# A change to a kernel

A Trainium2 kernel in raw Bass. Each change is traced through the code before it is run; then its result is given, and at the end why.

## The inputs

The reference program's inputs, by name, type and shape:

~~~text
x: float32 [64, 128, 512]
cond_512: float32 [64, 256]
L0_cond_k_aff_w: float32 [512, 256]
L0_cond_k_aff_b: float32 [512]
L0_cond_k_w: float32 [512, 512]
L0_cond_k_b: float32 [512]
L0_cond_o_aff_w: float32 [512, 256]
L0_cond_o_aff_b: float32 [512]
L0_cond_o_w: float32 [512, 512]
L0_cond_o_b: float32 [512]
L1_cond_W_dec: float32 [256, 15390]
L1_cond_b_dec: float32 [15390]
L1_cond_V: float32 [30, 512]
~~~

## The kernel

This version passes the check below. Parts that the changes do not touch are left out, as marked.

~~~python
import concourse.bass as bass
from concourse import mybir
from contextlib import ExitStack
def cond_resid_kernel(
    nc: bass.Bass,
    x: bass.AP,
    cond: bass.AP,
    k_aff_w: bass.AP,
    k_aff_b: bass.AP,
    k_w: bass.AP,
    k_b: bass.AP,
    o_aff_w: bass.AP,
    o_aff_b: bass.AP,
    o_w: bass.AP,
    o_b: bass.AP,
    W_dec: bass.AP,
    b_dec: bass.AP,
    V: bass.AP,
    out: bass.AP,
):
    f32 = mybir.dt.float32
    f32r = mybir.dt.float32r
    bf16 = mybir.dt.bfloat16
    ALU = mybir.AluOpType
    ACT = mybir.ActivationFunctionType
    AX = mybir.AxisListType
    B, N, F = x.shape
    S = cond.shape[1]
    K = V.shape[0]
    H = 16
    D = F // H
    P = 128
    Q = 4
    T = B // Q
    KT = F // P
    ST = S // P
    TOK = Q * N
    GG = N // 8
    E = 2 * H
    DQ = 2
    KP = 32
    SCALE = float(D) ** -0.5
    EPS = 1e-8
    BIG = 1e30
    COLS = H * N
    SK, DK, SO, DO = range(4)
    NPAR = 4 * KT * Q
    ctx = ExitStack()
    with ctx:
        def sb(name, shape, dt=f32):
            return ctx.enter_context(nc.sbuf_tensor(name, shape, dt))
        def sem(name):
            return ctx.enter_context(nc.semaphore(name))
        arena = sb("arena", [P, 8192 + 6 * 2048 + 2048 + 3 * 2048])
        at = [0]
        def cut(n):
            at[0] += n
            return arena[:, at[0] - n:at[0]]
        blockdiag = cut(8192)
        x1t = cut(2048)
        aq = cut(2048)
        an = cut(2048)
        pr = cut(2048)
        vt = cut(2048)
        yb = cut(2048)
        xtok = cut(2048)
        xtb = cut(6144)
        bd = blockdiag.rearrange("p (c m) -> p c m", c=Q)
        bd_scores = blockdiag.rearrange("p (q c e g) -> p q c e g", q=Q, c=4, e=E)
        bd_probs = blockdiag.rearrange("p (c g q e) -> p c g q e", c=Q, g=GG, q=Q)
        kn_v = x1t.rearrange("p (m q n) -> p m q n", m=KT, q=Q)
        kq_v = aq.rearrange("p (e c g) -> p e c g", e=E, c=4)
        kq_s = aq.rearrange("p (m k n) -> p m k n", m=KT, k=4)
        v_v = vt.rearrange("p (g q d) -> p g q d", g=GG, q=Q)
        aq_v = aq.rearrange("p (e c g) -> p e c g", e=E, c=4)
        aq_s = aq.rearrange("p (m k n) -> p m k n", m=KT, k=4)
        an_v = an.rearrange("p (m q n) -> p m q n", m=KT, q=Q)
        x1_v = x1t.rearrange("p (m q n) -> p m q n", m=KT, q=Q)
        yb_v = yb.rearrange("p (q f) -> p q f", q=Q)
        xtok_v = xtok.rearrange("p (q f) -> p q f", q=Q)
        xtb_v = xtb.rearrange("p (s m q n) -> p s m q n", s=3, m=KT, q=Q)
        hi = sb("hi", [P, KT, TOK], f32r)
        lo = sb("lo", [P, KT, TOK], f32r)
        w_hi = [sb(f"w_hi{n}", [P, KT, F], f32r) for n in range(2)]
        w_lo = [sb(f"w_lo{n}", [P, KT, F], f32r) for n in range(2)]
        md = sb("md", [P, GG * Q, 32], f32r)
        rmax = sb("rmax", [P, GG * Q])
        par = sb("par", [P, T, NPAR])
        pst = sb("pst", [P, 3, NPAR])
        ubias = sb("ubias", [P, T])
        ub_st = sb("ub_st", [P, 3])
# ... lines 92 to 95 left out
        v_lo = sb("v_lo", [P, Q, F], f32r)
        kp = sb("kp", [P, 4, E, GG])
        ident = sb("ident", [P, P])
        eye32 = sb("eye32", [P, 32])
        ones_bd = sb("ones_bd", [P, P])
        neg_bd = sb("neg_bd", [P, P], f32r)
        mask_l = sb("mask_l", [2, P], bf16)
        mask_r = sb("mask_r", [2, TOK], bf16)
        aff_b = sb("aff_b", [P, 2, KT])
# ... lines 105 to 119 left out
        CI = 8
        CH = P // CI
        CC = CI * K
        NC = 4
        wc = [arena[:, 12288 + 4 * CC * n:12288 + 4 * CC * (n + 1)].rearrange("p (m h c) -> p m h c", m=ST, h=2)
              for n in range(NC)]
        u_raw = xtb[:, 2048:2048 + P * K]
        us = [a.rearrange("p (t q k) -> p t q k", t=T, q=Q)
              for a in (vt, yb, an, pr)]
        u_dram = nc.dram_tensor("u_scratch", [T, P, KT, Q, KP], f32)
        Gp = ctx.enter_context(nc.psum_tensor("Gp", [P, 4, TOK], f32))
        Wp = ctx.enter_context(nc.psum_tensor("Wp", [P, 4, TOK], f32))
        def g_bank(j):
            return Gp[:, j, :]
        def w_bank(j):
            return Wp[:, j, :]
# ... lines 136 to 138 left out
        ld_wc = [sem(f"ld_wc{n}") for n in range(NC)]
        st_u = [sem("st_u0"), sem("st_u1")]
        made_ident, made_masks, padded = sem("made_ident"), sem("made_masks"), sem("padded")
        cst = sem("cst")
        cst_part = sem("cst_part")
        zeroed = sem("zeroed")
        pe_ct, act_ct = sem("pe_ct"), sem("act_ct")
        pe_aff, act_aff = sem("pe_aff"), sem("act_aff")
        pe_sty, dve_sty, act_sty = sem("pe_sty"), sem("dve_sty"), sem("act_sty")
        pe_w, act_whi, act_wsq, dve_wlo = sem("pe_w"), sem("act_whi"), sem("act_wsq"), sem("dve_wlo")
        pe_dem, dve_dem, pool_style = sem("pe_dem"), sem("dve_dem"), sem("pool_style")
        dve_sum, act_root, dve_newton = sem("dve_sum"), sem("act_root"), sem("dve_newton")
        act_ln, act_rec, dve_zlo = sem("act_ln"), sem("act_rec"), sem("dve_zlo")
        act_vhi, dve_vlo = sem("act_vhi"), sem("dve_vlo")
        pe_ul, act_ul = sem("pe_ul"), sem("act_ul")
        pe_u, act_u, pe_ut, dve_u, dve_pad, dve_clear = (
# ... lines 155 to 157 left out
        k0_moved = sem("k0_moved")
        k_moved, a_moved = sem("k_moved"), sem("a_moved")
        stored = [sem(f"stored{b}") for b in range(Q)]
        pe_t, pe_q, pe_s, pe_m, pe_d, pe_v, pe_pv, pe_o, pe_z, pe_y, pe_x = (
            sem(n) for n in ("pe_t", "pe_q", "pe_s", "pe_m", "pe_d", "pe_v", "pe_pv", "pe_o", "pe_z", "pe_y", "pe_x"))
        pe_hilo = sem("pe_hilo")
        act_hi, act_xtb, act_k, act_v, act_exp, act_aq, act_ahi, act_z, act_y, act_bp = (
            sem(n) for n in ("act_hi", "act_xtb", "act_k", "act_v", "act_exp", "act_aq", "act_ahi", "act_z", "act_y", "act_bp"))
        dve_lo, dve_max, dve_div, dve_bp, dve_bs, dve_alo, dve_x1, dve_out, dve_kp = (
            sem(n) for n in ("dve_lo", "dve_max", "dve_div", "dve_bp", "dve_bs", "dve_alo", "dve_x1", "dve_out", "dve_kp"))
        pool_md, pool_par, pool_ub = sem("pool_md"), sem("pool_par"), sem("pool_ub")
        def steps(eng, body):
            for t in (0, 1):
                body(t, t % 3, True, True, t >= 1)
            with eng.Fori(0, (T - 4) // 3) as triple:
                for n in range(2, 5):
                    body(3 * triple + n, n % 3, True, True, True)
            for t in (T - 2, T - 1, T):
                body(t, t % 3, t < T - 1, t < T, True)
        def later(t):
            return type(t) is not int or t >= 2
        block = ctx.enter_context(nc.Block())
        @block.sync
        def _(sp):
# ... lines 182 to 184 left out
            for w, a in enumerate((k_aff_b, o_aff_b)):
                sp.dma_start(aff_b[:, w, :], a.rearrange("(t p) -> p t", p=P),
                             allow_slow_non_contiguous=True).then_inc(ld_small, 16)
            for w, a in enumerate((k_w, o_w)):
                sp.dma_start(w_in[w], a.rearrange("(t p) i -> p t i", p=P)).then_inc(ld_w[w], 16)
            for w, a in enumerate((k_b, o_b)):
                sp.dma_start(bias[:, w, :], a.rearrange("(t p) -> p t", p=P),
                             allow_slow_non_contiguous=True).then_inc(ld_bias, 16)
            for n in range(2 * CH):
                pair, ch = n // CH, n % CH
# ... lines 195 to 209 left out
            def body(t, r, nxt, cur, prev):
                static = type(t) is int
                at_once = (lambda v: v) if static else sp.to_reg
                t_of_next, k_of_next = at_once(4 * (t + 2)), at_once(4 * (t + 2))
                aq_made, tiles_before = at_once(4 * (t + 1)), at_once(4 * t)
                a_moves, steps_before = at_once(256 * t), at_once(t)
                outs = [at_once(4 * (t - 1) + b + 1) for b in range(Q)]
                if nxt:
                    if not static or t < T - 2:
                        sp.wait_ge(pe_t, t_of_next)
                        sp.dma_start(xtok_v, x[bass.ds(Q * (t + 2), Q)].rearrange("q n f -> n q f")).then_inc(x_in, 16)
                    sp.wait_ge(act_k, k_of_next)
                    if prev:
                        sp.wait_ge(a_moved, a_moves)
                    for k in range(4):
                        for q in range(Q):
                            sp.dma_start(kq_s[D * q:D * (q + 1), :, k, :], kn_v[D * k:D * (k + 1), :, q, :])\
                              .then_inc(k_moved, 16)
                if cur:
                    sp.wait_ge(act_aq, aq_made)
                    if prev:
                        sp.wait_ge(act_ahi, tiles_before)
                        sp.wait_ge(dve_alo, tiles_before)
                    for k in range(4):
                        for q in range(Q):
                            sp.dma_start(an_v[D * k:D * (k + 1), :, q, :], aq_s[D * q:D * (q + 1), :, k, :])\
                              .then_inc(a_moved, 16)
                    if prev:
                        sp.wait_ge(pe_z, steps_before)
                    sp.dma_start(ust[:, :, :, :], u_dram[t]).then_inc(u_in, 16)
                if prev:
                    for b in range(Q):
                        sp.wait_ge(dve_out, outs[b])
                        sp.dma_start(out[Q * (t - 1) + b], yb_v[:, b, :]).then_inc(stored[b], 16)
# ... lines 244 to 247 left out
        def _(pool):
            pool.memset(ident[:, :], 0.0).then_inc(cst_part, 1)
            pool.wait_ge(cst_part, 1)
            pool.affine_select(out=ident[:, :], in_=ident[:, :], compare_op=ALU.not_equal, fill=1.0, base=0,
                               pattern=[[-1, P]], channel_multiplier=1).then_inc(made_ident, 1)
# ... lines 253 to 269 left out
            pool.tensor_copy(pst[:, 0, KT * Q:2 * KT * Q], par[:, 0, KT * Q:2 * KT * Q]).then_inc(pool_style, 1)
            pool.wait_ge(dve_dem, 2)
            pool.tensor_copy(pst[:, 0, 2 * KT * Q:NPAR], par[:, 0, 2 * KT * Q:NPAR]).then_inc(pool_par, 1)
            pool.memset(ones_bd[:, :], 0.0).then_inc(cst_part, 1)
            pool.memset(neg_bd[:, :].bitcast(f32), 0.0).then_inc(cst_part, 1)
            pool.memset(mask_l[:, :], 0.0).then_inc(cst_part, 1)
            pool.memset(mask_r[:, :], -BIG).then_inc(cst_part, 1)
            pool.wait_ge(cst_part, 5)
            for m, fill in ((mask_l, 1.0), (mask_r, 0.0)):
                v = m[:, :].rearrange("k (a e) -> k a e", e=2)
                pool.affine_select(out=v, in_=v, compare_op=ALU.not_equal, fill=fill, base=0,
                                   pattern=[[0, v.shape[1]], [-1, 2]], channel_multiplier=1).then_inc(made_masks, 1)
            for q in range(Q):
                r = slice(32 * q, 32 * (q + 1))
                pool.memset(ones_bd[r, r], 1.0).then_inc(cst, 1)
                pool.memset(neg_bd[r, r].bitcast(f32), -1.0).then_inc(cst, 1)
                pool.tensor_copy(eye32[r, :], ident[r, r]).then_inc(cst, 1)
            pool.wait_ge(cst, 12)
            pool.wait_ge(act_k, 4)
            for k in range(4):
                for q in range(Q):
                    pool.dma_start(kq_s[D * q:D * (q + 1), :, k, :], kn_v[D * k:D * (k + 1), :, q, :])\
                        .then_inc(k0_moved, 16)
            pool.wait_ge(act_ul, 1)
            def body(t, r, nxt, cur, prev):
                if nxt:
                    if later(t):
                        pool.wait_ge(dve_x1, 4 * (t - 1))
                    pool.tensor_copy(pst[:, (r + 1) % 3, :],
                                     par[:, bass.ds(t + 1, 1), :].rearrange("p a n -> p (a n)")).then_inc(pool_par, 1)
                if cur:
                    if later(t):
                        pool.wait_ge(dve_zlo, t - 1)
                    pool.tensor_copy(ub_st[:, r:r + 1], ubias[:, bass.ds(t, 1)]).then_inc(pool_ub, 1)
                    for j in range(4):
                        pool.wait_ge(dve_max, 4 * t + j + 1)
                        if prev:
                            pool.wait_ge(pe_m, 4 * (t - 1) + j + 1)
                        c = slice(16 * j, 16 * (j + 1))
                        pool.tensor_tensor(md[:, c, :], rmax[:, c].unsqueeze(2).to_broadcast([P, 16, 32]),
                                           eye32[:, :].unsqueeze(1).to_broadcast([P, 16, 32]), ALU.mult)\
                            .then_inc(pool_md, 1)
            steps(pool, body)
        @block.tensor
        def _(pe):
# ... lines 315 to 334 left out
            def u_chunk(n):
                pe.wait_ge(ld_wc[n % NC], 32 * (n // NC + 1))
                if n >= 2:
                    pe.wait_ge(act_u, n - 1)
                for m in range(ST):
                    for h in range(2):
                        last = pe.matmul(w_bank(2 + n % 2)[B * h:B * (h + 1), 0:CC], ct[:, m, :], wc[n % NC][:, m, h, :],
                                         start=(m == 0), stop=(m == ST - 1))
                last.then_inc(pe_u, 1)
            def transpose_u(pair):
                pe.wait_ge(act_u, CH * (pair + 1))
                for n in range(8):
                    if pair or n >= 4:
                        pe.wait_ge(dve_u, 2 * (8 * pair + n - 3))
                    else:
                        pe.wait_ge(act_k, n + 1)
                    for k in range(4 * n, min(4 * n + 4, K)):
                        last = pe.transpose(g_bank(n % 4)[:, (k % 4) * P:(k % 4 + 1) * P],
                                            u_raw.rearrange("p (i k) -> p i k", k=K)[:, :, k], ident[:, :])
                    last.then_inc(pe_ut, 1)
            def demodulation(w, o):
                if o == 0:
                    pe.wait_ge(act_wsq, 4 * (w + 1))
                    pe.wait_ge(dve_sty, 2)
                for i in range(KT):
                    last = pe.matmul(w_bank(w)[:, o * B:(o + 1) * B], w_sq[w][:, i, o * P:(o + 1) * P],
                                     sty2[:, w, i, :], start=(i == 0), stop=(i == KT - 1))
                if o == KT - 1:
                    last.then_inc(pe_dem, 1)
# ... lines 364 to 403 left out
            for m in range(KT):
                def bank_free(m):
                    pe.wait_ge(dve_lo, m + 1)
                def part_ready(i):
                    if m == 0:
                        pe.wait_ge(act_hi, i + 1)
                        pe.wait_ge(dve_lo, i + 1)
                project(0, (m,), g_bank, pe_q, bank_free, part_ready, pe_hilo if m == 3 else None)
            for n in range(12, CH):
# ... lines 413 to 423 left out
                u_chunk(n)
            transpose_u(1)
            pe.wait_ge(made_masks, 2)
            pe.wait_ge(cst, 12)
            def body(t, r, nxt, cur, prev):
                def second_layer_left(bank):
                    pe.wait_ge(act_y, 4 * (t - 2) + bank + 1)
                if nxt:
                    pe.wait_ge(x_in, 16 * (t + 2))
                    for i in range(KT):
# ... lines 434 to 440 left out
                        for q in range(Q):
                            last = pe.transpose(w_bank(i)[:, q * N:(q + 1) * N], xtok_v[:, q, i * P:(i + 1) * P],
                                                ident[:, :])
                        last.then_inc(pe_t, 1)
                if cur:
                    pe.wait_ge(dve_kp, t + 1)
                    pe.wait_ge(dve_bs, t + 1)
                    for j in range(4):
                        if later(t):
                            pe.wait_ge(dve_out, 4 * (t - 2) + j + 1)
                        elif prev:
                            pe.wait_ge(act_aq, 4 * (t - 1) + j + 1)
# ... lines 453 to 456 left out
                        for g in range(4 * j, 4 * j + 4):
                            for c in range(4):
                                last = pe.matmul(g_bank(j)[32 * c:32 * (c + 1), (g % 4) * P:(g % 4 + 1) * P],
                                                 kp[:, c, :, g], bd_scores[:, :, c, :, g],
                                                 start=False, stop=False, skip_group_check=True)
                        last.then_inc(pe_s, 1)
                    for j in range(4):
                        if nxt:
                            pe.wait_ge(act_xtb, 4 * (t + 1) + j + 1)
                            pe.wait_ge(dve_lo, 4 * (t + 1) + j + 1)
                        else:
                            second_layer_left(j)
                        for g in range(4 * j, 4 * j + 4):
                            last = pe.transpose(w_bank(j)[:, (g % 4) * P:(g % 4 + 1) * P],
                                                kp[:, :, :, g].rearrange("p c e -> p (c e)"), ident[:, :])
                        last.then_inc(pe_v, 1)
                def k_projection(*tiles):
                    def bank_free(m):
                        pe.wait_ge(act_v, 4 * t + m + 1)
                    def part_ready(i):
                        if 0 in tiles:
                            pe.wait_ge(act_hi, 4 * (t + 1) + i + 1)
                            pe.wait_ge(dve_lo, 4 * (t + 1) + i + 1)
                    project(0, tiles, w_bank, pe_q, bank_free, part_ready, pe_hilo if 3 in tiles else None)
                if nxt:
                    k_projection(0)
                    k_projection(1)
                if cur:
                    for j in range(4):
                        pe.wait_ge(pool_md, 4 * t + j + 1)
                        pe.matmul(g_bank(j), neg_bd[:, :], md[:, 16 * j:16 * (j + 1), :].rearrange("p a e -> p (a e)"),
                                  start=False, stop=True, skip_group_check=True).then_inc(pe_m, 1)
                if nxt:
                    k_projection(2)
                    k_projection(3)
                if cur:
                    for j in range(4):
                        pe.wait_ge(act_exp, 4 * t + j + 1)
                        pe.matmul(g_bank(j), ones_bd[:, :], pr[:, 512 * j:512 * (j + 1)], start=True, stop=True)\
                            .then_inc(pe_d, 1)
                if prev:
                    def bank_free(m):
                        if nxt:
                            pe.wait_ge(act_k, 4 * (t + 1) + m + 1)
                        elif cur:
                            pe.wait_ge(act_v, 4 * t + m + 1)
                        else:
                            second_layer_left(m)
                    def part_ready(i):
                        pe.wait_ge(act_ahi, 4 * (t - 1) + i + 1)
                        pe.wait_ge(dve_alo, 4 * (t - 1) + i + 1)
                    for tiles in ((0, 1), (2,), (3,)):
                        project(1, tiles, w_bank, pe_o, bank_free, part_ready)
                if cur:
                    pe.wait_ge(act_v, 4 * (t + 1))
                    for j in range(4):
                        if j % 2 == 0:
                            pe.wait_ge(dve_bp, 2 * t + j // 2 + 1)
                            pe.wait_ge(act_bp, 2 * t + j // 2 + 1)
                        for g in range(4 * j, 4 * j + 4):
                            for q in range(Q):
                                last = pe.matmul(g_bank(j)[32 * q:32 * (q + 1), (g % 4) * P:(g % 4 + 1) * P],
                                                 v_v[:, g, q, :], bd_probs[:, :, g, q, :], start=True, stop=True)
                        last.then_inc(pe_pv, 1)
                if prev:
                    pe.wait_ge(dve_x1, 4 * t)
# ... lines 523 to 543 left out
        def _(act):
# ... lines 545 to 557 left out
            def raw_u(n):
                ch = n % CH
                act.wait_ge(pe_u, n + 1)
                if n == CH:
                    act.wait_ge(pe_ut, 8)
                act.activation(u_raw[:, ch * CC:(ch + 1) * CC], w_bank(2 + n % 2)[:, 0:CC], ACT.Copy)\
                    .then_inc(act_u, 1)
# ... lines 565 to 611 left out
            for n in range(CH, 2 * CH):
                raw_u(n)
            def factor(r, kind, i, q):
                n = (kind * KT + i) * Q + q
                return pst[:, r, n:n + 1]
            def body(t, r, nxt, cur, prev):
                if nxt:
                    act.wait_ge(pool_par, t + 2)
                    if later(t):
                        act.wait_ge(pe_o, 4 * (t - 1))
                        act.wait_ge(dve_x1, 4 * (t - 1))
                    else:
                        act.wait_ge(pe_q, 4 * (t + 1))
                    for i in range(KT):
                        act.wait_ge(pe_t, 4 * (t + 1) + i + 1)
                        for q in range(Q):
                            last = act.activation(hi[:, i, q * N:(q + 1) * N], w_bank(i)[:, q * N:(q + 1) * N],
# ... lines 629 to 632 left out
                if cur:
                    if prev:
                        act.wait_ge(pe_pv, 4 * t)
                    else:
                        for pair in range(2):
                            act.wait_ge(st_u[pair], 32)
                    for j in range(4):
                        act.wait_ge(pe_v, 4 * t + j + 1)
                        act.activation(vt[:, 512 * j:512 * (j + 1)], w_bank(j), ACT.Copy).then_inc(act_v, 1)
                def k_out(m):
                    act.wait_ge(pe_q, 4 * (t + 1) + m + 1)
                    for q in range(Q):
                        last = act.activation(kn_v[:, m, q, :], w_bank(m)[:, q * N:(q + 1) * N], ACT.Identity,
                                              bias=bias[:, 0, m:m + 1], scale=factor((r + 1) % 3, DK, m, q))
                    last.then_inc(act_k, 1)
                if nxt:
                    if cur:
                        if prev:
                            act.wait_ge(k_moved, 256 * t)
                        else:
                            act.wait_ge(k0_moved, 256)
                    if later(t):
                        act.wait_ge(pe_x, 4 * (t - 1))
                    k_out(0)
                    k_out(1)
                if cur:
                    if prev:
                        act.wait_ge(dve_bp, 2 * t)
                        act.wait_ge(act_bp, 2 * t)
                    for j in range(4):
                        act.wait_ge(pe_m, 4 * t + j + 1)
                        act.activation(pr[:, 512 * j:512 * (j + 1)], g_bank(j), ACT.Exp, scale=SCALE)\
                            .then_inc(act_exp, 1)
                def attended_hi(i):
                    if i == 0:
                        act.wait_ge(a_moved, 256 * t)
                    if not nxt:
                        act.wait_ge(pe_o, 4 * (t - 1))
                    elif i < KT - 1:
                        act.wait_ge(pe_hilo, 3 * (t + 1) + i + 1)
                    for q in range(Q):
                        last = act.activation(hi[:, i, q * N:(q + 1) * N], an_v[:, i, q, :], ACT.Copy,
                                              scale=factor((r + 2) % 3, SO, i, q))
                    last.then_inc(act_ahi, 1)
                if nxt:
                    k_out(2)
                if prev:
                    attended_hi(0)
                if nxt:
                    k_out(3)
                if prev:
                    for i in range(1, KT):
                        attended_hi(i)
                if cur:
                    for h in range(2):
                        for j in (2 * h, 2 * h + 1):
                            act.wait_ge(pe_d, 4 * t + j + 1)
                            act.activation(g_bank(j), g_bank(j), ACT.Ln).then_inc(act_ln, 1)
                        for j in (2 * h, 2 * h + 1):
                            act.wait_ge(act_ln, 4 * t + j + 1)
                            act.activation(g_bank(j), g_bank(j), ACT.Exp, scale=-1.0).then_inc(act_rec, 1)
                    for h in range(2):
                        act.wait_ge(dve_div, 4 * t + 2 * h + 2)
                        c = slice(1024 * h, 1024 * (h + 1))
                        for q in range(DQ, Q):
                            p = slice(32 * q, 32 * (q + 1))
                            last = act.activation(bd[p, q, c], pr[p, c], ACT.Copy)
                        last.then_inc(act_bp, 1)
                    if nxt:
                        act.wait_ge(dve_kp, t + 2)
                    if prev:
                        act.wait_ge(a_moved, 256 * t)
                    for j in range(4):
                        act.wait_ge(pe_pv, 4 * t + j + 1)
                        act.activation(aq_v[:, :, :, 4 * j:4 * (j + 1)],
                                       g_bank(j).rearrange("p (g c e) -> p e c g", g=4, c=4), ACT.Copy)\
                            .then_inc(act_aq, 1)
                if prev:
                    act.wait_ge(pe_z, t)
                    act.wait_ge(pool_ub, t)
                    if later(t):
                        act.wait_ge(pe_y, 4 * (t - 1))
                    act.activation(z_hi[:, :], w_bank(0)[:, 0:N], ACT.Identity,
                                   bias=ub_st[:, (r + 2) % 3:(r + 2) % 3 + 1]).then_inc(act_z, 1)
                    for b in range(Q):
                        act.wait_ge(pe_y, 4 * (t - 1) + b + 1)
                        if later(t):
                            act.wait_ge(stored[b], 16 * (t - 1))
                        act.activation(yb_v[:, b, :], w_bank(b), ACT.Copy).then_inc(act_y, 1)
            steps(act, body)
        @block.vector
        def _(dve):
# ... lines 725 to 740 left out
            def add_eps(w):
                dve.wait_ge(pe_dem, w + 1)
                dve.tensor_scalar(dem[:, w, :], w_bank(w)[:, 0:KT * B], EPS, None, ALU.add).then_inc(dve_sum, 1)
# ... lines 744 to 759 left out
            def u_with_bias(pair):
                for n in range(8):
                    ks = min(4, K - 4 * n)
                    dve.wait_ge(pe_ut, 8 * pair + n + 1)
                    for h in range(2):
                        dve.tensor_tensor(us[2 * pair + h][:, :, :, 4 * n:4 * n + ks].rearrange("p t q k -> p (t q) k"),
                                          g_bank(n % 4)[:, 0:ks * P].rearrange("p (k h b) -> p h b k", h=2, b=B)[:, h],
                                          bdec[:, 2 * pair + h, 4 * n:4 * n + ks].unsqueeze(1).to_broadcast([P, B, ks]),
                                          ALU.add).then_inc(dve_u, 1)
# ... lines 769 to 795 left out
            for q in range(Q):
                p = slice(32 * q, 32 * (q + 1))
                last = dve.tensor_copy(bd[p, q, :], spare[p, :])
            last.then_inc(dve_bs, 1)
            dve.wait_ge(pe_u, 2 * CH)
            for n in range(2, 4):
                dve.memset(us[n][:, :, :, K:KP], 0.0).then_inc(dve_pad, 1)
            dve.wait_ge(dve_pad, 5)
            u_with_bias(1)
            def factor(r, kind, i, q):
                n = (kind * KT + i) * Q + q
                return pst[:, r, n:n + 1]
            def body(t, r, nxt, cur, prev):
                if nxt:
                    dve.wait_ge(pool_par, t + 2)
                    for i in range(KT):
                        dve.wait_ge(act_xtb, 4 * (t + 1) + i + 1)
                        for q in range(Q):
                            c = slice(q * N, (q + 1) * N)
                            last = dve.scalar_tensor_tensor(out=lo[:, i, c], in0=w_bank(i)[:, c],
                                                            scalar=factor((r + 1) % 3, SK, i, q),
                                                            in1=hi[:, i, c].bitcast(f32),
                                                            op0=ALU.mult, op1=ALU.subtract)
                        last.then_inc(dve_lo, 1)
                if cur:
                    if prev:
                        dve.wait_ge(pool_md, 4 * t)
                    for j in range(4):
                        dve.wait_ge(pe_s, 4 * t + j + 1)
                        dve.tensor_reduce(rmax[:, 16 * j:16 * (j + 1)],
                                          g_bank(j).rearrange("p (a e) -> p a e", e=32), axis=AX.X, op=ALU.max)\
                            .then_inc(dve_max, 1)
                if prev:
                    for i in range(KT):
                        dve.wait_ge(act_ahi, 4 * (t - 1) + i + 1)
                        for q in range(Q):
                            c = slice(q * N, (q + 1) * N)
                            last = dve.scalar_tensor_tensor(out=lo[:, i, c], in0=an_v[:, i, q, :],
                                                            scalar=factor((r + 2) % 3, SO, i, q),
                                                            in1=hi[:, i, c].bitcast(f32),
                                                            op0=ALU.mult, op1=ALU.subtract)
                        last.then_inc(dve_alo, 1)
                if cur:
                    for h in range(2):
                        for j in (2 * h, 2 * h + 1):
                            dve.wait_ge(act_rec, 4 * t + j + 1)
                            c = slice(512 * j, 512 * (j + 1))
                            dve.tensor_tensor(pr[:, c], pr[:, c], g_bank(j), ALU.mult).then_inc(dve_div, 1)
                        dve.wait_ge(dve_div, 4 * t + 2 * h + 2)
                        c = slice(1024 * h, 1024 * (h + 1))
                        for q in range(DQ):
                            p = slice(32 * q, 32 * (q + 1))
                            last = dve.tensor_copy(bd[p, q, c], pr[p, c])
                        last.then_inc(dve_bp, 1)
                if prev:
                    if not nxt:
                        dve.wait_ge(pe_x, 4 * (t - 1))
                    if nxt:
                        dve.wait_ge(k_moved, 256 * (t + 1))
                    for m in range(4):
                        dve.wait_ge(pe_o, 4 * (t - 1) + m + 1)
                        for q in range(Q):
                            last = dve.scalar_tensor_tensor(out=x1_v[:, m, q, :], in0=w_bank(m)[:, q * N:(q + 1) * N],
                                                            scalar=factor((r + 2) % 3, DO, m, q),
                                                            in1=xtb_v[:, (r + 2) % 3, m, q, :],
                                                            op0=ALU.mult, op1=ALU.add)
                        last.then_inc(dve_x1, 1)
                if nxt:
                    dve.wait_ge(k_moved, 256 * (t + 1))
                    dve.wait_ge(pe_v, 4 * (t + 1))
                    dve.tensor_copy(kp[:, :, :, :].rearrange("p c e g -> p e c g"), kq_v).then_inc(dve_kp, 1)
                if prev:
                    dve.wait_ge(act_z, t)
                    dve.scalar_tensor_tensor(out=z_lo[:, :], in0=w_bank(0)[:, 0:N],
                                             scalar=ub_st[:, (r + 2) % 3:(r + 2) % 3 + 1],
                                             in1=z_hi[:, :].bitcast(f32), op0=ALU.add, op1=ALU.subtract)\
                        .then_inc(dve_zlo, 1)
                if nxt:
                    dve.wait_ge(pe_pv, 4 * (t + 1))
                    dve.wait_ge(dve_kp, t + 2)
                    for q in range(Q):
                        p = slice(32 * q, 32 * (q + 1))
# ... lines 878 to 885 left out
_INS = ['x', 'cond_512', 'L0_cond_k_aff_w', 'L0_cond_k_aff_b', 'L0_cond_k_w', 'L0_cond_k_b', 'L0_cond_o_aff_w',
        'L0_cond_o_aff_b', 'L0_cond_o_w', 'L0_cond_o_b', 'L1_cond_W_dec', 'L1_cond_b_dec', 'L1_cond_V']
def kernel(**inputs):
# ... lines 889 to 894 left out
    for name in _INS:
        a = _np.ascontiguousarray(inputs[name])
        arrays[f"in_{name}_dram"] = a
        args.append(nc.dram_tensor(f"in_{name}_dram", a.shape, _mybir.dt.from_np(a.dtype), kind="ExternalInput").ap())
    shape = inputs['x'].shape
    args.append(nc.dram_tensor("out_0_dram", shape, _mybir.dt.float32, kind="ExternalOutput").ap())
# ... lines 901 to 904 left out
~~~

## The check

Each version is built for the chip and then run in the instruction-level simulator with its race detector on. The run must end, and the outputs must be finite and agree with the reference within bounds. A version can fail by a data race, a semaphore race, a deadlock, NaN or inf, wrong values, a read of memory that it has not written, or a refusal by the build. The simulator fills memory that was never written with NaN and refuses most reads of bytes that still belong to an earlier tile.

## Change 1, to the kernel above

~~~diff
--- before.py
+++ after.py
@@ -51,7 +51,7 @@
             return ctx.enter_context(nc.sbuf_tensor(name, shape, dt))
         def sem(name):
             return ctx.enter_context(nc.semaphore(name))
-        arena = sb("arena", [P, 8192 + 6 * 2048 + 2048 + 3 * 2048])
+        arena = sb("arena", [P, 8192 + 7 * 2048 + 2048 + 3 * 2048])
         at = [0]
         def cut(n):
             at[0] += n
@@ -64,17 +64,19 @@
         vt = cut(2048)
         yb = cut(2048)
         xtok = cut(2048)
+        kn = cut(2048)
         xtb = cut(6144)
         bd = blockdiag.rearrange("p (c m) -> p c m", c=Q)
         bd_scores = blockdiag.rearrange("p (q c e g) -> p q c e g", q=Q, c=4, e=E)
         bd_probs = blockdiag.rearrange("p (c g q e) -> p c g q e", c=Q, g=GG, q=Q)
-        kn_v = x1t.rearrange("p (m q n) -> p m q n", m=KT, q=Q)
+        kn_v = kn.rearrange("p (m q n) -> p m q n", m=KT, q=Q)
         kq_v = aq.rearrange("p (e c g) -> p e c g", e=E, c=4)
         kq_s = aq.rearrange("p (m k n) -> p m k n", m=KT, k=4)
         v_v = vt.rearrange("p (g q d) -> p g q d", g=GG, q=Q)
         aq_v = aq.rearrange("p (e c g) -> p e c g", e=E, c=4)
         aq_s = aq.rearrange("p (m k n) -> p m k n", m=KT, k=4)
         an_v = an.rearrange("p (m q n) -> p m q n", m=KT, q=Q)
+        turned = x1t
         x1_v = x1t.rearrange("p (m q n) -> p m q n", m=KT, q=Q)
         yb_v = yb.rearrange("p (q f) -> p q f", q=Q)
         xtok_v = xtok.rearrange("p (q f) -> p q f", q=Q)
@@ -83,8 +85,9 @@
         lo = sb("lo", [P, KT, TOK], f32r)
         w_hi = [sb(f"w_hi{n}", [P, KT, F], f32r) for n in range(2)]
         w_lo = [sb(f"w_lo{n}", [P, KT, F], f32r) for n in range(2)]
-        md = sb("md", [P, GG * Q, 32], f32r)
         rmax = sb("rmax", [P, GG * Q])
+        rsum = sb("rsum", [P, GG * Q])
+        rinv = sb("rinv", [P, GG * Q])
         par = sb("par", [P, T, NPAR])
         pst = sb("pst", [P, 3, NPAR])
         ubias = sb("ubias", [P, T])
@@ -96,9 +99,6 @@
         v_lo = sb("v_lo", [P, Q, F], f32r)
         kp = sb("kp", [P, 4, E, GG])
         ident = sb("ident", [P, P])
-        eye32 = sb("eye32", [P, 32])
-        ones_bd = sb("ones_bd", [P, P])
-        neg_bd = sb("neg_bd", [P, P], f32r)
         mask_l = sb("mask_l", [2, P], bf16)
         mask_r = sb("mask_r", [2, TOK], bf16)
         aff_b = sb("aff_b", [P, 2, KT])
@@ -125,7 +125,7 @@
               for n in range(NC)]
         u_raw = xtb[:, 2048:2048 + P * K]
         us = [a.rearrange("p (t q k) -> p t q k", t=T, q=Q)
-              for a in (vt, yb, an, pr)]
+              for a in (vt, yb, an, x1t)]
         u_dram = nc.dram_tensor("u_scratch", [T, P, KT, Q, KP], f32)
         Gp = ctx.enter_context(nc.psum_tensor("Gp", [P, 4, TOK], f32))
         Wp = ctx.enter_context(nc.psum_tensor("Wp", [P, 4, TOK], f32))
@@ -139,7 +139,6 @@
         ld_wc = [sem(f"ld_wc{n}") for n in range(NC)]
         st_u = [sem("st_u0"), sem("st_u1")]
         made_ident, made_masks, padded = sem("made_ident"), sem("made_masks"), sem("padded")
-        cst = sem("cst")
         cst_part = sem("cst_part")
         zeroed = sem("zeroed")
         pe_ct, act_ct = sem("pe_ct"), sem("act_ct")
@@ -148,7 +147,7 @@
         pe_w, act_whi, act_wsq, dve_wlo = sem("pe_w"), sem("act_whi"), sem("act_wsq"), sem("dve_wlo")
         pe_dem, dve_dem, pool_style = sem("pe_dem"), sem("dve_dem"), sem("pool_style")
         dve_sum, act_root, dve_newton = sem("dve_sum"), sem("act_root"), sem("dve_newton")
-        act_ln, act_rec, dve_zlo = sem("act_ln"), sem("act_rec"), sem("dve_zlo")
+        dve_zlo = sem("dve_zlo")
         act_vhi, dve_vlo = sem("act_vhi"), sem("dve_vlo")
         pe_ul, act_ul = sem("pe_ul"), sem("act_ul")
         pe_u, act_u, pe_ut, dve_u, dve_pad, dve_clear = (
@@ -158,14 +157,16 @@
         k0_moved = sem("k0_moved")
         k_moved, a_moved = sem("k_moved"), sem("a_moved")
         stored = [sem(f"stored{b}") for b in range(Q)]
-        pe_t, pe_q, pe_s, pe_m, pe_d, pe_v, pe_pv, pe_o, pe_z, pe_y, pe_x = (
-            sem(n) for n in ("pe_t", "pe_q", "pe_s", "pe_m", "pe_d", "pe_v", "pe_pv", "pe_o", "pe_z", "pe_y", "pe_x"))
+        pe_t, pe_q, pe_s, pe_v, pe_pv, pe_o, pe_z, pe_y, pe_x = (
+            sem(n) for n in ("pe_t", "pe_q", "pe_s", "pe_v", "pe_pv", "pe_o", "pe_z", "pe_y", "pe_x"))
         pe_hilo = sem("pe_hilo")
         act_hi, act_xtb, act_k, act_v, act_exp, act_aq, act_ahi, act_z, act_y, act_bp = (
             sem(n) for n in ("act_hi", "act_xtb", "act_k", "act_v", "act_exp", "act_aq", "act_ahi", "act_z", "act_y", "act_bp"))
-        dve_lo, dve_max, dve_div, dve_bp, dve_bs, dve_alo, dve_x1, dve_out, dve_kp = (
-            sem(n) for n in ("dve_lo", "dve_max", "dve_div", "dve_bp", "dve_bs", "dve_alo", "dve_x1", "dve_out", "dve_kp"))
-        pool_md, pool_par, pool_ub = sem("pool_md"), sem("pool_par"), sem("pool_ub")
+        dve_sub, dve_rsum, dve_inv, dve_prob, dve_turned = (
+            sem(n) for n in ("dve_sub", "dve_rsum", "dve_inv", "dve_prob", "dve_turned"))
+        dve_lo, dve_max, dve_bp, dve_bs, dve_alo, dve_x1, dve_out, dve_kp = (
+            sem(n) for n in ("dve_lo", "dve_max", "dve_bp", "dve_bs", "dve_alo", "dve_x1", "dve_out", "dve_kp"))
+        pool_par, pool_ub = sem("pool_par"), sem("pool_ub")
         def steps(eng, body):
             for t in (0, 1):
                 body(t, t % 3, True, True, t >= 1)
@@ -270,21 +271,13 @@
             pool.tensor_copy(pst[:, 0, KT * Q:2 * KT * Q], par[:, 0, KT * Q:2 * KT * Q]).then_inc(pool_style, 1)
             pool.wait_ge(dve_dem, 2)
             pool.tensor_copy(pst[:, 0, 2 * KT * Q:NPAR], par[:, 0, 2 * KT * Q:NPAR]).then_inc(pool_par, 1)
-            pool.memset(ones_bd[:, :], 0.0).then_inc(cst_part, 1)
-            pool.memset(neg_bd[:, :].bitcast(f32), 0.0).then_inc(cst_part, 1)
             pool.memset(mask_l[:, :], 0.0).then_inc(cst_part, 1)
             pool.memset(mask_r[:, :], -BIG).then_inc(cst_part, 1)
-            pool.wait_ge(cst_part, 5)
+            pool.wait_ge(cst_part, 3)
             for m, fill in ((mask_l, 1.0), (mask_r, 0.0)):
                 v = m[:, :].rearrange("k (a e) -> k a e", e=2)
                 pool.affine_select(out=v, in_=v, compare_op=ALU.not_equal, fill=fill, base=0,
                                    pattern=[[0, v.shape[1]], [-1, 2]], channel_multiplier=1).then_inc(made_masks, 1)
-            for q in range(Q):
-                r = slice(32 * q, 32 * (q + 1))
-                pool.memset(ones_bd[r, r], 1.0).then_inc(cst, 1)
-                pool.memset(neg_bd[r, r].bitcast(f32), -1.0).then_inc(cst, 1)
-                pool.tensor_copy(eye32[r, :], ident[r, r]).then_inc(cst, 1)
-            pool.wait_ge(cst, 12)
             pool.wait_ge(act_k, 4)
             for k in range(4):
                 for q in range(Q):
@@ -301,14 +294,6 @@
                     if later(t):
                         pool.wait_ge(dve_zlo, t - 1)
                     pool.tensor_copy(ub_st[:, r:r + 1], ubias[:, bass.ds(t, 1)]).then_inc(pool_ub, 1)
-                    for j in range(4):
-                        pool.wait_ge(dve_max, 4 * t + j + 1)
-                        if prev:
-                            pool.wait_ge(pe_m, 4 * (t - 1) + j + 1)
-                        c = slice(16 * j, 16 * (j + 1))
-                        pool.tensor_tensor(md[:, c, :], rmax[:, c].unsqueeze(2).to_broadcast([P, 16, 32]),
-                                           eye32[:, :].unsqueeze(1).to_broadcast([P, 16, 32]), ALU.mult)\
-                            .then_inc(pool_md, 1)
             steps(pool, body)
         @block.tensor
         def _(pe):
@@ -424,7 +409,6 @@
                 u_chunk(n)
             transpose_u(1)
             pe.wait_ge(made_masks, 2)
-            pe.wait_ge(cst, 12)
             def body(t, r, nxt, cur, prev):
                 def second_layer_left(bank):
                     pe.wait_ge(act_y, 4 * (t - 2) + bank + 1)
@@ -458,7 +442,7 @@
                             for c in range(4):
                                 last = pe.matmul(g_bank(j)[32 * c:32 * (c + 1), (g % 4) * P:(g % 4 + 1) * P],
                                                  kp[:, c, :, g], bd_scores[:, :, c, :, g],
-                                                 start=False, stop=False, skip_group_check=True)
+                                                 start=False, stop=True, skip_group_check=True)
                         last.then_inc(pe_s, 1)
                     for j in range(4):
                         if nxt:
@@ -481,19 +465,8 @@
                 if nxt:
                     k_projection(0)
                     k_projection(1)
-                if cur:
-                    for j in range(4):
-                        pe.wait_ge(pool_md, 4 * t + j + 1)
-                        pe.matmul(g_bank(j), neg_bd[:, :], md[:, 16 * j:16 * (j + 1), :].rearrange("p a e -> p (a e)"),
-                                  start=False, stop=True, skip_group_check=True).then_inc(pe_m, 1)
-                if nxt:
-                    k_projection(2)
-                    k_projection(3)
-                if cur:
-                    for j in range(4):
-                        pe.wait_ge(act_exp, 4 * t + j + 1)
-                        pe.matmul(g_bank(j), ones_bd[:, :], pr[:, 512 * j:512 * (j + 1)], start=True, stop=True)\
-                            .then_inc(pe_d, 1)
+                if nxt:
+                    k_projection(2, 3)
                 if prev:
                     def bank_free(m):
                         if nxt:
@@ -634,8 +607,7 @@
                     if prev:
                         act.wait_ge(pe_pv, 4 * t)
                     else:
-                        for pair in range(2):
-                            act.wait_ge(st_u[pair], 32)
+                        act.wait_ge(st_u[0], 32)
                     for j in range(4):
                         act.wait_ge(pe_v, 4 * t + j + 1)
                         act.activation(vt[:, 512 * j:512 * (j + 1)], w_bank(j), ACT.Copy).then_inc(act_v, 1)
@@ -646,23 +618,16 @@
                                               bias=bias[:, 0, m:m + 1], scale=factor((r + 1) % 3, DK, m, q))
                     last.then_inc(act_k, 1)
                 if nxt:
-                    if cur:
-                        if prev:
-                            act.wait_ge(k_moved, 256 * t)
-                        else:
-                            act.wait_ge(k0_moved, 256)
-                    if later(t):
-                        act.wait_ge(pe_x, 4 * (t - 1))
+                    if prev:
+                        act.wait_ge(k_moved, 256 * t)
+                    else:
+                        act.wait_ge(k0_moved, 256)
                     k_out(0)
-                    k_out(1)
-                if cur:
-                    if prev:
-                        act.wait_ge(dve_bp, 2 * t)
-                        act.wait_ge(act_bp, 2 * t)
-                    for j in range(4):
-                        act.wait_ge(pe_m, 4 * t + j + 1)
-                        act.activation(pr[:, 512 * j:512 * (j + 1)], g_bank(j), ACT.Exp, scale=SCALE)\
-                            .then_inc(act_exp, 1)
+                if cur:
+                    for h in range(2):
+                        act.wait_ge(dve_sub, 4 * t + 2 * h + 2)
+                        c = slice(1024 * h, 1024 * (h + 1))
+                        act.activation(pr[:, c], pr[:, c], ACT.Exp, scale=SCALE).then_inc(act_exp, 1)
                 def attended_hi(i):
                     if i == 0:
                         act.wait_ge(a_moved, 256 * t)
@@ -675,28 +640,22 @@
                                               scale=factor((r + 2) % 3, SO, i, q))
                     last.then_inc(act_ahi, 1)
                 if nxt:
+                    k_out(1)
+                for i in range(KT - 1):
+                    if prev:
+                        attended_hi(i)
+                if nxt:
                     k_out(2)
-                if prev:
-                    attended_hi(0)
-                if nxt:
                     k_out(3)
                 if prev:
-                    for i in range(1, KT):
-                        attended_hi(i)
+                    attended_hi(KT - 1)
                 if cur:
                     for h in range(2):
-                        for j in (2 * h, 2 * h + 1):
-                            act.wait_ge(pe_d, 4 * t + j + 1)
-                            act.activation(g_bank(j), g_bank(j), ACT.Ln).then_inc(act_ln, 1)
-                        for j in (2 * h, 2 * h + 1):
-                            act.wait_ge(act_ln, 4 * t + j + 1)
-                            act.activation(g_bank(j), g_bank(j), ACT.Exp, scale=-1.0).then_inc(act_rec, 1)
-                    for h in range(2):
-                        act.wait_ge(dve_div, 4 * t + 2 * h + 2)
+                        act.wait_ge(dve_turned, 2 * t + h + 1)
                         c = slice(1024 * h, 1024 * (h + 1))
                         for q in range(DQ, Q):
                             p = slice(32 * q, 32 * (q + 1))
-                            last = act.activation(bd[p, q, c], pr[p, c], ACT.Copy)
+                            last = act.activation(bd[p, q, c], turned[p, c], ACT.Copy)
                         last.then_inc(act_bp, 1)
                     if nxt:
                         act.wait_ge(dve_kp, t + 2)
@@ -818,40 +777,67 @@
                                                             op0=ALU.mult, op1=ALU.subtract)
                         last.then_inc(dve_lo, 1)
                 if cur:
-                    if prev:
-                        dve.wait_ge(pool_md, 4 * t)
                     for j in range(4):
                         dve.wait_ge(pe_s, 4 * t + j + 1)
                         dve.tensor_reduce(rmax[:, 16 * j:16 * (j + 1)],
                                           g_bank(j).rearrange("p (a e) -> p a e", e=32), axis=AX.X, op=ALU.max)\
                             .then_inc(dve_max, 1)
-                if prev:
-                    for i in range(KT):
-                        dve.wait_ge(act_ahi, 4 * (t - 1) + i + 1)
-                        for q in range(Q):
-                            c = slice(q * N, (q + 1) * N)
-                            last = dve.scalar_tensor_tensor(out=lo[:, i, c], in0=an_v[:, i, q, :],
-                                                            scalar=factor((r + 2) % 3, SO, i, q),
-                                                            in1=hi[:, i, c].bitcast(f32),
-                                                            op0=ALU.mult, op1=ALU.subtract)
-                        last.then_inc(dve_alo, 1)
-                if cur:
+                    for j in range(4):
+                        dve.wait_ge(dve_max, 4 * t + j + 1)
+                        c = slice(512 * j, 512 * (j + 1))
+                        dve.tensor_tensor(pr[:, c].rearrange("p (a e) -> p a e", e=32),
+                                          g_bank(j).rearrange("p (a e) -> p a e", e=32),
+                                          rmax[:, 16 * j:16 * (j + 1)].unsqueeze(2).to_broadcast([P, 16, 32]),
+                                          ALU.subtract).then_inc(dve_sub, 1)
                     for h in range(2):
-                        for j in (2 * h, 2 * h + 1):
-                            dve.wait_ge(act_rec, 4 * t + j + 1)
-                            c = slice(512 * j, 512 * (j + 1))
-                            dve.tensor_tensor(pr[:, c], pr[:, c], g_bank(j), ALU.mult).then_inc(dve_div, 1)
-                        dve.wait_ge(dve_div, 4 * t + 2 * h + 2)
+                        dve.wait_ge(act_exp, 2 * t + h + 1)
+                        dve.tensor_reduce(rsum[:, 32 * h:32 * (h + 1)],
+                                          pr[:, 1024 * h:1024 * (h + 1)].rearrange("p (a e) -> p a e", e=32),
+                                          axis=AX.X, op=ALU.add).then_inc(dve_rsum, 1)
+                    dve.wait_ge(dve_rsum, 2 * t + 2)
+                    dve.reciprocal(rinv[:, :], rsum[:, :]).then_inc(dve_inv, 1)
+                    dve.wait_ge(dve_inv, t + 1)
+                    for h in range(2):
+                        v = pr[:, 1024 * h:1024 * (h + 1)].rearrange("p (a e) -> p a e", e=32)
+                        dve.tensor_tensor(v, v, rinv[:, 32 * h:32 * (h + 1)].unsqueeze(2).to_broadcast([P, 32, 32]),
+                                          ALU.mult).then_inc(dve_prob, 1)
+                def attended_lo(i):
+                    dve.wait_ge(act_ahi, 4 * (t - 1) + i + 1)
+                    for q in range(Q):
+                        c = slice(q * N, (q + 1) * N)
+                        last = dve.scalar_tensor_tensor(out=lo[:, i, c], in0=an_v[:, i, q, :],
+                                                        scalar=factor((r + 2) % 3, SO, i, q),
+                                                        in1=hi[:, i, c].bitcast(f32),
+                                                        op0=ALU.mult, op1=ALU.subtract)
+                    last.then_inc(dve_alo, 1)
+                if prev:
+                    attended_lo(0)
+                    attended_lo(1)
+                if cur:
+                    if later(t):
+                        dve.wait_ge(pe_x, 4 * (t - 1))
+                    elif not prev:
+                        dve.wait_ge(st_u[1], 32)
+                    for h in range(2):
+                        dve.wait_ge(dve_prob, 2 * t + h + 1)
+                        c = slice(1024 * h, 1024 * (h + 1))
+                        dve.transpose(turned[:, c], pr[:, c]).then_inc(dve_turned, 1)
+                if prev:
+                    attended_lo(2)
+                    attended_lo(3)
+                if cur:
+                    for h in range(2):
+                        dve.wait_ge(dve_turned, 2 * t + h + 1)
                         c = slice(1024 * h, 1024 * (h + 1))
                         for q in range(DQ):
                             p = slice(32 * q, 32 * (q + 1))
-                            last = dve.tensor_copy(bd[p, q, c], pr[p, c])
+                            last = dve.tensor_copy(bd[p, q, c], turned[p, c])
                         last.then_inc(dve_bp, 1)
                 if prev:
                     if not nxt:
                         dve.wait_ge(pe_x, 4 * (t - 1))
-                    if nxt:
-                        dve.wait_ge(k_moved, 256 * (t + 1))
+                    if cur:
+                        dve.wait_ge(act_bp, 2 * (t + 1))
                     for m in range(4):
                         dve.wait_ge(pe_o, 4 * (t - 1) + m + 1)
                         for q in range(Q):
~~~

### Trace

1. Hunks in order.
- `arena` grows from 28672 to 30720 fp32 per partition; new cut `kn` at 22528..24576; `xtb` moves to 24576..30720.
- `kn_v` now views `kn`; `turned` aliases `x1t`.
- `md`, `eye32`, `ones_bd`, `neg_bd` removed; `rsum`, `rinv` added, [128, 64].
- `us[3]` moves from `pr` to `x1t`.
- Semaphores removed: `cst`, `act_ln`, `act_rec`, `pe_m`, `pe_d`, `dve_div`, `pool_md`. Added: `dve_sub`, `dve_rsum`, `dve_inv`, `dve_prob`, `dve_turned`.
- Pool: `cst_part` wait 5 becomes 3; constants and `md` loop go.
- PE: score matmuls take `stop=True`; max and sum matmuls go; `k_projection(2, 3)`.
- ACT: `st_u[1]` wait dropped; `pe_x` wait dropped; Exp in place on `pr`; `k_out`/`attended_hi` reordered; `bd` copied from `turned`.
- DVE: max, subtract, sum, reciprocal, scale, transpose into `turned`; `attended_lo` split; the `k_moved` wait before `x1_v` becomes `act_bp`.

2. Space. `arena` adds 8192 B. Removed: `md` 64×32×4 = 8192, `eye32` 128, `ones_bd` and `neg_bd` 512 each. Added 512. The net is −640 B. `wc` spans arena 12288 to 12288 + 16·CC; with u_raw = 128·K ≤ 4096, K ≤ 32 and the end is at most 16384, far from the shifted cuts.

3. `cst_part`: ident memset, `mask_l`, `mask_r` give 3; the old 5 included the two removed memsets, so the counts agree. `pool.wait_ge(cst, 12)` and PE's copy go together with the only data they guarded.

4. Does x1t hold `us[3]` safely in the prologue? Writers are `dve.memset(us[n][..., K:KP])` and `u_with_bias(1)`. The k values now go to `kn`, so the prologue DMAs from `kn_v` no longer touch x1t. The first body write is `dve.transpose(turned...)` at t=0, behind `dve.wait_ge(st_u[1], 32)`. ACT's `vt` write keeps `st_u[0]`, the pair 0/1 = `vt`, `yb`. `an` (us[2], pair 1) is first written by SP at t=0 after `act_aq ≥ 4`, which follows `pe_pv`, `dve_bp`, `dve_turned`, hence `st_u[1]`. Lines 105–119, the prologue writes of k and `spare` are left out.

5. `pr`: the first body write is now the DVE subtract at t=0, read by Exp after `dve_sub ≥ 4t+2h+2` (t=0: 2, 4; t=5: 22, 24). At t+1 the subtract overwrites `pr`, last read by the transposes of t; DVE has passed `wait_ge(dve_turned, 2t+2)`. Exp of t is covered by `act_exp ≥ 2t+2`. ACT no longer reads `pr` for `bd`, so the removed `dve_bp`/`act_bp` waits have nothing left to guard.

6. Softmax chain. `act_exp` now rises 2 per step; DVE waits `2t+h+1` (t=0: 1, 2; t=T−1: 2T−1, 2T). `rmax` read after `dve_max ≥ 4t+j+1`; its rewrite at t+1 follows `act_exp`, which follows `dve_sub ≥ 4t+4`. `rsum` → `dve_rsum ≥ 2t+2` → `rinv` → `dve_inv ≥ t+1` → scale → `dve_prob`. The scale overwrites `pr` after both sums finished. `rsum`, `rinv` rewrites at t+1 come after the `dve_prob` waits of t. Each same-engine read-after-write carries a wait, as the Trainium skill, "VectorE: DVE Perf Modes", requires.

7. G banks. PE's PV matmul overwrites `g_bank(j)` after `dve_bp`, `act_bp ≥ 2t+j//2+1`. `dve_bp` is issued after DVE saw `act_exp ≥ 2t+2`, so all four subtracts are done. Only DVE reads G between scores and PV; the subtract has one PSUM input. The PV matmuls use `start=True`; the opening mask matmul (453–456) is left out, and `stop=True` changes no bits.

8. Values. In each 32×32 block, partitions 32c+e come from `kp[:, c, :, g]` and columns from `bd_scores[:, :, c, :, g]`, the same vectors, so S is symmetric. Old: `md[p,a,e] = rmax[p,a]·δ(p,e)`, so `neg_bd` subtracted the column's max and `ones_bd` summed down partitions: normalised per column. New: normalised per row, then transposed per block: turned[p,a,e] = exp(S[e,p] − max_e)/sum_e, which equals the old entry by symmetry. The DVE transpose is blockwise 32×32, matching blocks of [128, 1024] fp32 SBUF to SBUF. The mask, by parity of e on both sides, is symmetric; each row's maximum is subtracted before Exp, so each sum is ≥ 1 and the reciprocal is finite.

9. `turned` against x1. Readers of x1 for tile t−2 are PE's `pe_z`/`pe_x` group and possibly `dve_out`, both left out. The transpose at t≥2 waits `pe_x ≥ 4(t−1)`, the count that previously guarded `k_out` writing x1t. At t=1, x1t holds turned of t=0: DVE's copies increment `dve_bp`, ACT's `act_bp`. Is ACT's read of step 0 done before the t=1 transpose? DVE waited `act_exp ≥ 4` at t=1; Exp at t=1 follows `dve_sub ≥ 6`, after `pe_s`, after `dve_bs ≥ 2`, issued after DVE's `wait_ge(pe_pv, 4)`, which PE reached only after `dve_bp`, `act_bp ≥ 2`. Ordered.

10. x1 write in step t overwrites turned(t). ACT's reads: `act_bp ≥ 2(t+1)`. DVE's own copies: no wait on `dve_bp`; this is a write after read on DVE's in-order queue, several waits later. The kernel's waits on `dve_bp` come via `pe_o`? PE issues `project(1)` before its `dve_bp` wait, so `pe_o` does not cover it. The copies read before the later instruction writes on a strict-FIFO engine; the Trainium skill, "PSUM — Partial Sum Buffer", states FIFO for VectorE, and its measured hazard is read-after-write only. At t=T, `cur` is false and `pe_x ≥ 4(T−1)` remains. A residual risk.

11. `kn`: `k_out` at t waits `k_moved ≥ 256t` (t=1: the 16 DMAs of step 0) or `k0_moved`. Closed.

12. `hi`/`lo`. New order runs `attended_hi(0..2)` before `k_out(2)`, `k_out(3)`. They wait `pe_hilo ≥ 3(t+1)+i+1`, raised by `k_projection(2, 3)`, whose banks need `act_v ≥ 4t+4`, issued earlier on ACT. `attended_hi(3)` follows `k_out(3)`'s `pe_q ≥ 4(t+1)+4`. With tiles (2, 3) together, how `project` increments `pe_q` and `pe_hilo` is left out; `project(1, (0, 1), ...)` shows pairs are accepted. `lo[:, i]` is rewritten after `act_ahi`, inheriting the same order.

13. Deadlock at t=2. DVE's transpose needs `pe_x ≥ 4`, raised at the end of PE step 1. `attended_lo(2,3)` need `act_ahi`, issued on ACT before its `dve_turned` wait. ACT's Exp needs `dve_sub`, which needs `pe_s`. PE's `project(1)` needs `act_k`, `dve_alo`; PV needs `dve_bp`, issued before DVE's `pe_o` wait. ACT's `act_bp` precedes `dve_kp ≥ t+2`. No cycle forms.

14. Weighing. No certain fault follows from the printed lines. The riskiest new access is the `x1_v` write over `turned`: ACT's reads are closed by `dve.wait_ge(act_bp, 2 * (t + 1))`, DVE's own reads rest on queue order, so a data race there ranks first among possibilities, then `pe_hilo` coverage of tile 2. The forecast is a pass.

Verdict before the run: it passes the check (chance of passing: 57 in 100).

### Result

The version failed with a data race.

~~~text
RaceCondition: Single-core race (core 0)
WRITE(arena) without proper synchronization with prior op READ(arena) which is DVE instruction #185, but this WRITE is only synchronized with DVE instructions through #184.
Prior Instruction I-5203 : DVE TensorCopy wait:S[dve_turned]>=3 out=[dt.float32@arena_set:[[30720, 32], [1, 1024]]] in=[dt.float32@arena_set+8192:[[30720, 32], [1, 1024]]] 
Current Instruction I-5210 : DVE TensorScalarPtr wait:S[pe_o]>=1 out=[dt.float32@arena_set+8192:[[30720, 128], [1, 128]]] in=[dt.float32@Wp_set:[[2048, 128], [1, 128]], dt.float32@pst_set+48:[[192, 128], [1, 1]], dt.float32@arena_set+24576:[[30720, 128], [1, 128]]] op0=AluOpType.mult reverse0=False op1=AluOpType.add reverse1=False apply_transpose=False is_tensor_scalar_addr=False is_scalar_tensor_tensor=True is_tensor_tensor_scan=False negate_second_output=False 
~~~

## Trying a fix

Step 10 found this: I-5203, with `dve_turned` >= 3, is the t=1 copy of `turned` (arena+8192) for h=0, q=0; I-5210, with `pe_o` >= 1, is the first `x1_v` write. Queue order does not suffice; DVE needs its own `dve_bp` count beside `act_bp`.

~~~diff
--- before.py
+++ after.py
@@ -839,4 +839,5 @@
                     if cur:
                         dve.wait_ge(act_bp, 2 * (t + 1))
+                        dve.wait_ge(dve_bp, 2 * (t + 1))
                     for m in range(4):
                         dve.wait_ge(pe_o, 4 * (t - 1) + m + 1)
~~~

Two `dve_bp` increments per step make 2(t+1) cover every copy out of `turned` issued so far, all earlier in the same queue, so the wait adds no cycle and no space. The other rewrites of `pr`, `rsum`, `rinv` and `rmax` already follow waits. The remaining risk is a fault first visible from t=2, such as readers of x1 in left-out lines that `pe_x` does not cover. A pass is expected. Chance of passing: 86 in 100.

The patched version passed the check.

The pass confirms that the missing order was DVE's own `dve_bp` count. At 2(t+1) that wait covers both halves' copies before `x1_v` is written, so the patch cures the fault. "Queue order does not suffice" is shown for the detector only; the patched version was not run on a chip. The printed code shows no second place to mend.

## Why change 1 failed

The rule comes from the message: a DVE write needs synchronization with an earlier read of the same bytes, even on one engine. Before the change the copies read `pr`, whose next write followed ACT's `act.wait_ge(dve_bp, 2 * t)`.

Harm on a chip is not shown, and the Trainium skill, "VectorE: DVE Perf Modes", speaks against it. By its model of held instructions, an op whose SBUF output starts in another quadrant than the last SBUF output starts only when every earlier Vector instruction has finished. The last copy, for q=1, writes `bd` from partition 32, and the next DVE compute instruction, the first `x1_v` write, starts at partition 0, so it is held. By that model the added wait states for the detector an order that the chip already keeps. The order then rests on where the operands start, and step 10 did not argue from that.

The trace in hindsight. Step 10 reached the exact pair, then excused the gap with "The copies read before the later instruction writes on a strict-FIFO engine", and step 14 forecast a pass.

That step took FIFO issue for completion order and rested on a write-after-read hazard not having been measured. The printed code showed the need. The kernel before the change had `act.wait_ge(act_bp, 2 * t)`, by which ACT waited on its own copies out of `pr` before its Exp overwrote `pr`. Step 5 closes the same kind of DVE write after read on `pr` with `dve_turned`. The change added `act_bp` for ACT's half of the copies and nothing for DVE's half.

"Several waits later" does not help either: `dve_turned` for the second half, `act_bp` and `pe_o` stand between the reported copy and the write, and none of them waits for that copy to complete.

The second suspicion, `pe_hilo` coverage, concerns lines that stand unchanged in the patched version, and they did not fail there.

To carry over. When a change aliases a new buffer onto one that is written later in the same step, list every reader of the alias, including those on the writer's own engine. Check that the overwrite is ordered after each reader's completion, by a wait (direct or through other engines) or an explicit drain, because this race detector does not accept DVE queue order for a write after read.
